# A change to a kernel

A Trainium2 kernel in Tile for eight cores. Each change is traced through the code before it is run; then its result is given, and at the end why.

## The inputs

From the reference program:

~~~python
kernel_name = 'mk_seq_postln_d1_jaxref_r4_3f31a7'
_drawn_inputs = setup_float32
def setup_float32(seed: int=0):
    np.random.seed(seed)
    _w = jnp.asarray
    def _L0_attn_setup():
        import math
        import jax, jax.numpy as jnp
        import numpy as np
        NUM_HEADS = 32
        HIDDEN = 1024
        HEAD_DIM = HIDDEN // NUM_HEADS
        NEG_INF = -1e+30
        def _alibi_slopes(n: int) -> jnp.ndarray:
            cp2 = 2 ** math.floor(math.log2(n))
            base = 2.0 ** (-2.0 ** (-(math.log2(cp2) - 3)))
            slopes = base ** np.arange(1, cp2 + 1, dtype=np.float64)
            if cp2 != n:
                extra_base = 2.0 ** (-2.0 ** (-(math.log2(2 * cp2) - 3)))
                rem = min(cp2, n - cp2)
                extra = extra_base ** np.arange(1, 1 + 2 * rem, 2, dtype=np.float64)
                slopes = np.concatenate([slopes, extra])
            return jnp.asarray(slopes, dtype=jnp.float32)
        key = jax.random.key(0)
        k1, k2, k3 = jax.random.split(key, 3)
        B, S = (2, 512)
        hidden_states = jax.random.normal(k1, (B, S, HIDDEN), dtype=jnp.float32)
        Wqkv = jax.random.normal(k2, (HIDDEN, NUM_HEADS * HEAD_DIM + 2 * HEAD_DIM), dtype=jnp.float32) * 0.02
        Wo = jax.random.normal(k3, (HIDDEN, HIDDEN), dtype=jnp.float32) * 0.02
        return {'hidden_states': hidden_states, 'Wqkv': Wqkv, 'Wo': Wo}
    _L0_attn_in = _L0_attn_setup()
    def _L0_ffn_setup():
        import jax, jax.numpy as jnp
        import numpy as np
        GROUP_SIZE = 128
        QMAX = 7.0
        QMIN = -8.0
        def quantize_dequantize(w):
            out_f, in_f = w.shape
            wg = w.reshape(out_f, in_f // GROUP_SIZE, GROUP_SIZE)
            absmax = jnp.max(jnp.abs(wg), axis=-1, keepdims=True)
            scale = absmax / QMAX
            safe_scale = jnp.where(scale > 0, scale, 1.0)
            q = jnp.clip(jnp.round(wg / safe_scale), QMIN, QMAX)
            wq = q * scale
            return wq.reshape(out_f, in_f)
        key = jax.random.key(0)
        k1, k2, k3 = jax.random.split(key, 3)
        B, S, D_IN, D_OUT = (4, 512, 1024, 1024)
        x = jax.random.normal(k1, (B, S, D_IN), dtype=jnp.float32)
        weight = jax.random.normal(k2, (D_OUT, D_IN), dtype=jnp.float32) * 0.02
        bias = jax.random.normal(k3, (D_OUT,), dtype=jnp.float32) * 0.02
        return {'x': x, 'weight': weight, 'bias': bias}
    _L0_ffn_in = _L0_ffn_setup()
    _d = {'L0_attn_hidden_states': _L0_attn_in['hidden_states'], 'L0_attn_Wqkv': _L0_attn_in['Wqkv'], 'L0_attn_Wo': _L0_attn_in['Wo'], 'L0_ffn_weight': _L0_ffn_in['weight'], 'L0_ffn_bias': _L0_ffn_in['bias']}
    _x0 = _d['L0_attn_hidden_states']
    _d['L0_attn_hidden_states'] = jax.random.normal(jax.random.fold_in(jax.random.key(0), 1), (4, 1024, 1024), dtype=_x0.dtype)
    del _x0
    return _d
def setup_float32(seed=0):
    import zlib
    import numpy as np
    out = dict(_drawn_inputs(seed))
    spreads = {}
    factors = {'L0_ffn_bias': 3.407}
    for name, (base, spread) in spreads.items():
        noise = np.random.default_rng([zlib.crc32(name.encode()), seed]).standard_normal(out[name].shape)
        drawn = base * np.exp(spread * noise) if base else spread * noise
        out[name] = jnp.asarray(drawn.astype(out[name].dtype))
    for name, factor in factors.items():
        out[name] = (out[name] * factor).astype(out[name].dtype)
    return out
def setup_inputs():
    return {k: jnp.asarray(v).astype(jnp.bfloat16) for k, v in setup_float32(0).items()}
~~~

## The kernel

This version passes the check below. Parts that the changes do not touch are left out, as marked.

~~~python
import math
import ml_dtypes
import numpy as np
import concourse.bass as bass
from concourse import mybir
from concourse.libnrt import PhysicalAddress, get_dma_mask_from_physical, logical_to_physical_core_id
AF = mybir.ActivationFunctionType
ALU = mybir.AluOpType
AX = mybir.AxisListType
ET = mybir.EngineType
BF = mybir.dt.bfloat16
F32 = mybir.dt.float32
I32 = mybir.dt.int32
H = 1024
NHEAD = 32
D = 32
EPS = 1e-5
MAGIC = 12582912.0
NAUG = 1
NREL = 3
TINY = 1e-37
def input_shard_spec():
    return {}
def _slopes():
    base = 2.0 ** (-(2.0 ** (-(math.log2(NHEAD) - 3))))
    return base ** np.arange(1, NHEAD + 1, dtype=np.float64)
def _split(v, n):
    out, rem = [], np.asarray(v, np.float64)
    for _ in range(n):
        p = rem.astype(np.float32).astype(ml_dtypes.bfloat16)
        out.append(p)
        rem = rem - p.astype(np.float64)
    return out
# ... lines 34 to 78 left out
def _distance():
    p = np.arange(128)[:, None]
    return (np.arange(2048)[None, :] - 1024 - p).astype(np.float32)
def _exact(tc, ins, out, dist_d, id_d):
# ... lines 83 to 91 left out
    ):
        ident = wp.tile([128, 128], BF, name="x_id")
        nc.sync.dma_start(out=ident[:], in_=id_d[:, :])
        wq = wp.tile([128, 8, H + 64], BF, name="x_wq")
        nc.sync.dma_start(out=wq[:], in_=wqkv[:, :].rearrange("(t p) n -> p t n", p=128))
        wos = wp.tile([128, 8, H], BF, name="x_wo")
        nc.sync.dma_start(out=wos[:], in_=wo[:, :].rearrange("(t p) n -> p t n", p=128))
        bb = wp.tile([128, H], BF, name="x_bb")
        nc.sync.dma_start(out=bb[:], in_=bias[None, :].broadcast_to([128, H]))
        dist = wp.tile([128, 2048], F32, name="x_dist")
        nc.sync.dma_start(out=dist[:], in_=dist_d[:, :])
        neg = wp.tile([128, 2048], F32, name="x_neg")
        nc.vector.tensor_scalar(out=neg[:], in0=dist[:], scalar1=0.0, scalar2=-1e30, op0=ALU.is_gt, op1=ALU.mult)
        epst = wp.tile([128, 1], F32, name="x_eps")
        nc.vector.memset(epst[:], EPS)
        wall = wp.tile([128, 8, H], BF, name="x_wall")
        wk4 = wp.tile([128, 8, 4, 32], BF, name="x_wk4")
        nc.vector.tensor_copy(wk4[:], wq[:, :, None, H:H + 32].broadcast_to([128, 8, 4, 32]))
        def transpose8(dst, src):
            tp = pg.tile([128, 8, 128], BF, name="x_tp", tag="g")
            for t in range(8):
                nc.tensor.transpose(tp[:, t, :], src[:, 128 * t:128 * t + 128], ident[:])
            nc.vector.tensor_copy(dst, tp[:])
        for o in range(8):
            w = wk.tile([128, 8, 128], BF, name="x_w")
            nc.sync.dma_start(out=w[:], in_=wf[128 * o:128 * o + 128, :].rearrange("p (g i) -> p g i", g=8))
            sc = wk.tile([128, 8], F32, name="x_sc")
            nc.vector.tensor_reduce(out=sc[:], in_=w[:], axis=AX.X, op=ALU.max, apply_absolute_value=True)
            nc.vector.tensor_scalar(out=sc[:], in0=sc[:], scalar1=1.0 / 7.0, scalar2=None, op0=ALU.mult)
            sf = wk.tile([128, 8], F32, name="x_sf")
# ... lines 122 to 124 left out
            wd = wk.tile([128, 8, 128], F32, name="x_wd", tag="x_f32")
# ... lines 126 to 130 left out
        xT = wp.tile([128, 8, H], BF, name="x_xT")
        kT = wp.tile([128, H], BF, name="x_kT")
        v = wp.tile([128, 8, 32], BF, name="x_v")
        qT = wp.tile([128, 8, 128], BF, name="x_qT")
        def norm(r):
            bs = wk.tile([128, 2, 6], F32, name="x_bs")
            for hh in range(2):
                nc.vector.bn_stats(bs[:, hh, :], r[:, 512 * hh:512 * hh + 512])
            ag = wk.tile([128, 2], F32, name="x_ag")
            nc.vector.bn_aggr(ag[:], bs[:].rearrange("p a b -> p (a b)"))
            rs = wk.tile([128, 1], F32, name="x_rs")
            nc.scalar.activation(rs[:], ag[:, 1:2], AF.Sqrt, bias=epst[:, 0:1])
            nc.vector.reciprocal(rs[:], rs[:])
            nc.vector.tensor_scalar(out=r[:], in0=r[:], scalar1=ag[:, 0:1], scalar2=rs[:, 0:1], op0=ALU.subtract, op1=ALU.mult)
        with tc.For_i(0, 4, 1) as b:
            xt = wk.tile([128, H], BF, name="x_xt")
# ... lines 147 to 149 left out
            for hh in range(2):
                kp = pg.tile([128, 512], F32, name="x_kp", tag="g")
# ... lines 152 to 154 left out
            for kb in range(8):
                vp = pg.tile([128, 32], F32, name="x_vp", tag="g")
# ... lines 157 to 159 left out
            with tc.For_i(0, 1024, 128) as q0:
                xc = wk.tile([128, H], BF, name="x_xc")
                nc.sync.dma_start(out=xc[:], in_=x[bass.ds(b, 1), bass.ds(q0, 128), :])
                xcT = wk.tile([128, 8, 128], BF, name="x_xcT")
                transpose8(xcT[:], xc)
                for g in range(8):
                    qp = pg.tile([128, 128], F32, name="x_qp", tag="g")
# ... lines 167 to 169 left out
                dq = wk.tile([128, H], F32, name="x_dq")
                nc.vector.tensor_copy(dq[:], dist[:, bass.ds(1024 - q0, H)])
                nq = wk.tile([128, H], F32, name="x_nq")
                nc.vector.tensor_copy(nq[:], neg[:, bass.ds(1024 - q0, H)])
                at = wk.tile([128, H], BF, name="x_at")
                for h in range(NHEAD):
                    g, r = divmod(h, 4)
                    sl = slice(32 * r, 32 * r + 32)
                    sp = ps.tile([128, 2, 512], F32, name="x_s")
                    for hh in range(2):
                        nc.tensor.matmul(sp[:, hh, :], qT[sl, g, :], kT[sl, 512 * hh:512 * hh + 512], start=True, stop=True)
                    s = wk.tile([128, H], F32, name="x_s32", tag="x_f32")
                    nc.vector.scalar_tensor_tensor(out=s[:], in0=dq[:], scalar=float(slope[h]), in1=sp[:].rearrange("p a b -> p (a b)"), op0=ALU.mult, op1=ALU.add)
                    nc.vector.tensor_tensor(out=s[:], in0=s[:], in1=nq[:], op=ALU.add)
                    m = wk.tile([128, 3], F32, name="x_m")
                    nc.vector.tensor_reduce(out=m[:, 0:1], in_=s[:], axis=AX.X, op=ALU.max)
                    nc.vector.tensor_scalar(out=m[:, 1:2], in0=m[:, 0:1], scalar1=-1.0, scalar2=None, op0=ALU.mult)
                    e = wk.tile([128, H], BF, name="x_e")
                    nc.scalar.activation(e[:], s[:], AF.Exp, bias=m[:, 1:2], accum_out=m[:, 2:3])
                    eT = wk.tile([128, 8, 128], BF, name="x_eT")
                    transpose8(eT[:], e)
                    op = pg.tile([128, 32], F32, name="x_o", tag="g")
# ... lines 192 to 195 left out
                aT = wk.tile([128, 8, 128], BF, name="x_aT")
                transpose8(aT[:], at)
                r = wk.tile([128, H], F32, name="x_r")
                for hh in range(2):
                    rp = pg.tile([128, 512], F32, name="x_rp", tag="g")
# ... lines 201 to 204 left out
                y = wk.tile([128, H], BF, name="x_y")
                nc.vector.tensor_copy(y[:], r[:])
                transpose8(xcT[:], y)
                for hh in range(2):
                    up = pg.tile([128, 512], F32, name="x_up", tag="g")
# ... lines 210 to 217 left out
def kernel(tc, ins, outs):
# ... lines 219 to 233 left out
    SC = D ** -0.5
# ... lines 235 to 241 left out
    ):
        xo = [wp.tile([128, H], BF, name=f"xo{j}") for j in range(4)]
        xv = x.rearrange("b (c two) h -> b c two h", two=2)
        wkv = wp.tile([128, 8, 64], BF, name="wkv")
        wq = wp.tile([128, 8, H], BF, name="wq")
        wos = wp.tile([128, 8, H], BF, name="wos")
        ident = wp.tile([128, 128], BF, name="ident")
        ptab = wp.tile([128, 256], BF, name="ptab")
        am = wp.tile([128, NAUG, 512], BF, name="am")
        NG, NR = NHEAD - 4 * NREL, 4 * (NREL - NAUG)
        ew = wp.tile([128, 8 * (NG + NR)], F32, name="ew")
        eh = ew[:, 0:8 * NG].rearrange("p (k h) -> p k h", k=8)
        er = ew[:, 8 * NG:].rearrange("p (k h) -> p k h", k=8)
        rcz = wp.tile([128, 4, NR, 2], F32, name="rcz")
        vh = wp.tile([128, 8, NG, 33], BF, name="vh")
        sel = wp.tile([128, 8], F32, name="sel")
        wsh = wk.tile([128, 8, 128], BF, name="wsh", tag="rq")
        bb = wp.tile([128, H], BF, name="bb")
# ... lines 260 to 271 left out
        ones = wp.tile([128, 1], BF, name="ones")
        nc.vector.memset(ones[:], 1.0 / H)
        epst = wp.tile([128, 1], F32, name="epst")
        nc.vector.memset(epst[:], EPS)
        dum = wp.tile([128, 1], F32, name="dum")
        nc.vector.memset(dum[:], 1.0)
        nc.scalar.activation(dum[:], dum[:], AF.Exp)
        def rsqrt(y, v):
            e = nc.gpsimd
            yi, t = y.bitcast(I32), wk.tile([128, 2], F32, name="nwt", bufs=3)
            e.tensor_scalar(out=yi, in0=v.bitcast(I32), scalar1=-0.5, scalar2=float(0x5F3759DF), op0=ALU.mult, op1=ALU.add)
            e.tensor_scalar(out=t[:, 1:2], in0=v, scalar1=-0.5, scalar2=None, op0=ALU.mult)
            for _ in range(2):
                e.tensor_scalar(out=t[:, 0:1], in0=y, scalar1=y, scalar2=t[:, 1:2], op0=ALU.mult, op1=ALU.mult)
                e.tensor_scalar(out=y, in0=t[:, 0:1], scalar1=1.5, scalar2=y, op0=ALU.add, op1=ALU.mult)
        gt = wp.tile([128, 128], F32, name="gt")
        rcs = wp.tile([128, 4, NHEAD], F32, name="rcs")
        flags = wp.tile([128, 8, 16], BF, name="flags")
        mine = wp.tile([128, 16], BF, name="mine")
        nc.gpsimd.memset(mine[:], 0.0)
        one = wp.tile([128, 1], BF, name="one")
        nc.gpsimd.memset(one[:], 1.0)
        c128 = wp.tile([128, 1], F32, name="c128")
        nc.gpsimd.memset(c128[:], 128.0)
        vv = wp.tile([128, 8, 32], BF, name="vv")
        krv = wk.tile([128, 8, 64], BF, name="krv", tag="rT")
        wall = wp.tile([128, 8, 8, 128], BF, name="wall")
        every = [wp.tile([128, 8, H], BF, name=f"every{j}") for j in range(4)]
        fin = xo
        xT = wp.tile([128, 8, 512], BF, name="xT")
        kt = wp.tile([128, 8, 128], BF, name="kt")
        va = wp.tile([128, 8, 33], BF, name="va")
        qt = [wp.tile([128, 512], BF, name=f"qt{g}") for g in range(8)]
        NP = 3
        pt = [wp.tile([128, 4, H], BF, name=f"pt{i}") for i in range(NP)]
# ... lines 307 to 309 left out
        with tc.collective(replica_groups=[list(range(8))], shared_outs=[krv[:], vv[:], wall[:], flags[:]] + [e[:] for e in every], sems=30) as cc, tc.manual_schedule(engines={ET.PE, ET.DVE, ET.Activation}):
            k_sem, w_sem, v_sem = cc.sems[0], cc.sems[1], cc.sems[6]
            wz = wk.tile([128, 512], BF, name="wz", tag="at")
            nc.vector.memset(wz[:], 0.0)
            wps = pss.tile([128, 512], F32, name="wps", tag="s")
            for i in range(8):
                nc.tensor.matmul(wps[:], wz[:, 0:128], wz[:], start=True, stop=True)
            wk4 = wk.tile([128, 8, 4, 32], BF, name="wk4", tag="aT")
            nc.vector.tensor_copy(wk4[:], wkv[:, :, None, 0:32].broadcast_to([128, 8, 4, 32]))
            kvp = {i: pss.tile([128, 256], F32, name=f"kvp{i}", tag="s") for i in (1, 0)}
            def kvproj(j):
                for t in range(8):
                    nc.tensor.matmul(kvp[j // 2][:, 128 * (j % 2):128 * (j % 2) + 128], wk4[:, t, :, :].rearrange("p a b -> p (a b)"), xT[:, t, 128 * j:128 * j + 128], start=(j % 2 == 1 and t == 0), stop=(t == 7), skip_group_check=True)
            def vproj(b0, b1):
                vps = psg.tile([64, 8, 32], F32, name="vps", tag="gen")
                for kb in range(b0, b1):
                    for t in range(8):
                        nc.tensor.matmul(vps[:, kb, :], xT[:, t, 64 * kb:64 * kb + 64], wkv[:, t, 32:64], start=(kb == b0 and t == 0), stop=(t == 7), skip_group_check=True)
                nc.vector.tensor_copy(vv[0:64, b0:b1, :], vps[:, b0:b1, :])
            kto = wk.tile([128, 8, 64], BF, name="kto", tag="rT")
            def keys(b0):
                o, i = kto[:, b0:b0 + 4, :], kvp[b0 // 4][:].rearrange("p (a b) -> p a b", a=4)
                if b0:
                    nc.scalar.activation(o, i, AF.Copy, scale=SC)
                else:
                    nc.vector.tensor_scalar(out=o, in0=i, scalar1=SC, scalar2=None, op0=ALU.mult)
            last = None
            for k, j in enumerate((3, 2, 1, 0)):
                tp = psg.tile([128, 8, 128], BF, name="tp", tag="gen")
                tp2 = tp if k < 3 else pss.tile([128, 8, 128], BF, name="tp2", tag="s")
# ... lines 340 to 353 left out
            qp0 = psg.tile([128, 128], F32, name="qp0", tag="gen")
# ... lines 355 to 369 left out
            def values():
                vproj(4, 8)
                for arm in tc.SwitchCoreId([ET.Pool], n=128):
                    dst = PhysicalAddress.from_phys(logical_to_physical_core_id(arm.logical ^ 1))
                    mask = get_dma_mask_from_physical(arm.pa.phys, dst.phys)
                    n = bin(get_dma_mask_from_physical(dst.phys, arm.pa.phys)).count("1")
                    cc.remote_dma(vv[64:128], vv[0:64], remote_sem=v_sem, pid=dst.pnc, routing_id=dst.rid, dma_engine_mask=mask)
                    cc.wait_inc(v_sem, n, acquire=[vv[64:128]])
                nc.gpsimd.tensor_copy(va[:, :, 0:32], vv[:])
                for kb, n in ((0, 3), (3, 3), (6, 2)):
                    vrel(3, kb, n)
            def vr(j, kb):
                if j == 3:
                    a, o = xo[kb // 3], 34 * NR * (kb % 3)
                    return a[:, o:o + 34 * NR]
                t, o = (kb, 256 + 34 * NR) if j == 1 else (kb + 6, 256) if j == 0 else (kb, 256)
                return wq[:, t, o:o + 34 * NR]
            def vrel(j, kb, n):
                if j == 3:
                    o = xo[kb // 3][:, 0:34 * NR * n].rearrange("p (b x) -> p b x", b=n)
                else:
                    t, c = (kb, 256 + 34 * NR) if j == 1 else (kb + 6, 256) if j == 0 else (kb, 256)
                    o = wq[:, t:t + n, c:c + 34 * NR]
                o = o.rearrange("p b (h d) -> p b h d", h=NR)
                e = kb + 6 - 2 * j
                nc.gpsimd.tensor_tensor(out=o[:, :, :, 0:33], in0=va[:, kb:kb + n, None, :].broadcast_to([128, n, NR, 33]), in1=er[:, e:e + n, :, None].broadcast_to([128, n, NR, 33]), op=ALU.mult)
                nc.gpsimd.memset(o[:, :, :, 33:34], 1.0)
            def vweights(j, g, r, kb):
                if g < NAUG:
                    return va[:, kb, :]
                if g < NREL:
                    h = 4 * (g - NAUG) + r
                    return vr(j, kb)[:, 34 * h:34 * h + 34]
                return vh[:, kb, 4 * (g - NREL) + r, :]
# ... lines 404 to 407 left out
            def late_loads():
                nc.gpsimd.tensor_copy(wq[:, 0:1, 768:769], vv[:, 0:1, 0:1])
                nc.sync.dma_start(out=wq[:, :, 768:1024], in_=wqv[:, :, 768:1024])
                nc.gpsimd.tensor_copy(wos[:, 0:1, 0:1], vv[:, 0:1, 0:1])
                nc.sync.dma_start(out=wos[:], in_=wo[:, :].rearrange("(t p) n -> p t n", p=128))
                nc.sync.dma_start(out=gt[:], in_=gt_d[bass.ds(par, 1), :, :])
                nc.sync.dma_start(out=bb[:], in_=bf_[None, :].broadcast_to([128, H]))
            def qproj(g, c0, c1):
                st = {}
                def piece(t0, t1):
                    if t0 == 0:
                        st["qp"] = psg.tile([128, c1 - c0], F32, name="qp", tag="gen")
                    for t in range(t0, t1):
                        nc.tensor.matmul(st["qp"][:], wq[:, t, 128 * g:128 * g + 128], xT[:, t, c0:c1], start=(t == 0), stop=(t == 7))
                    if t1 == 8:
                        nc.vector.tensor_copy(qt[g][:, c0:c1], st["qp"][:])
                return lambda: piece(0, 4), lambda: piece(4, 8)
            def vheads(g):
                h0 = 4 * (g - NREL)
                nc.gpsimd.tensor_tensor(out=vh[:, :, h0:h0 + 4, :], in0=va[:, :, None, :].broadcast_to([128, 8, 4, 33]), in1=eh[:, :, h0:h0 + 4, None].broadcast_to([128, 8, 4, 33]), op=ALU.mult)
            def wprep():
                amx = wk.tile([128, 8], F32, name="amx", bufs=1)
                scl = wk.tile([128, 8], F32, name="scl", bufs=1)
                saf = wk.tile([128, 8], F32, name="saf", bufs=1)
                wf32 = wk.tile([128, 8, 128], F32, name="wf32", tag="u")
                ws = wk.tile([128, 2], F32, name="ws", bufs=1)
                idw = wk.tile([128, 8, 128], F32, name="idw", tag="u")
                wc = wk.tile([128, 8, 128], BF, name="wc", tag="aT")
                wT = wk.tile([128, H], BF, name="wT", tag="rT")
                def top(h=0):
                    nc.vector.tensor_reduce(out=amx[:, 4 * h:4 * h + 4], in_=wsh[:, 4 * h:4 * h + 4, :], axis=AX.X, op=ALU.max, apply_absolute_value=True)
                def scales():
                    top(1)
                    nc.vector.tensor_scalar(out=scl[:], in0=amx[:], scalar1=1.0 / 7.0, scalar2=None, op0=ALU.mult)
                    nc.vector.tensor_scalar(out=saf[:], in0=scl[:], scalar1=0.0, scalar2=None, op0=ALU.is_le)
                    nc.vector.tensor_tensor(out=saf[:], in0=saf[:], in1=scl[:], op=ALU.add)
                    nc.vector.reciprocal(saf[:], saf[:])
                    nc.gpsimd.tensor_tensor(out=wf32[:], in0=wsh[:], in1=saf[:, :, None].broadcast_to([128, 8, 128]), op=ALU.mult)
                def rounds():
                    nc.vector.tensor_scalar(out=wf32[:], in0=wf32[:], scalar1=MAGIC, scalar2=MAGIC, op0=ALU.add, op1=ALU.subtract)
                def clips():
                    nc.vector.tensor_scalar(out=wf32[:], in0=wf32[:], scalar1=7.0, scalar2=-8.0, op0=ALU.min, op1=ALU.max)
                    nc.gpsimd.tensor_tensor(out=wf32[:], in0=wf32[:], in1=scl[:, :, None].broadcast_to([128, 8, 128]), op=ALU.mult)
                    nc.gpsimd.tensor_tensor(out=idw[:], in0=ident[:, None, :].broadcast_to([128, 8, 128]), in1=sel[:, :, None].broadcast_to([128, 8, 128]), op=ALU.mult)
                part = wk.tile([128, 512], F32, name="part", tag="rq")
                def sums():
                    w = wf32[:].rearrange("p a b -> p (a b)")
                    nc.gpsimd.tensor_tensor(out=part[:], in0=w[:, 0:512], in1=w[:, 512:1024], op=ALU.add)
                    for k in (256, 128, 64):
                        nc.gpsimd.tensor_tensor(out=part[:, 0:k], in0=part[:, 0:k], in1=part[:, k:2 * k], op=ALU.add)
                def mean():
                    nc.vector.tensor_reduce(out=ws[:, 0:1], in_=part[:, 0:64], axis=AX.X, op=ALU.add)
                    nc.vector.tensor_scalar(out=ws[:, 0:1], in0=ws[:, 0:1], scalar1=1.0, scalar2=-1.0 / H, op0=ALU.add, op1=ALU.mult)
                def centre(h):
                    sl = slice(4 * h, 4 * h + 4)
                    nc.vector.scalar_tensor_tensor(out=wc[:, sl, :], in0=wf32[:, sl, :], scalar=ws[:, 0:1], in1=idw[:, sl, :], op0=ALU.add, op1=ALU.add)
                def share():
                    wtp = psg.tile([128, 8, 128], BF, name="wtp", tag="gen")
                    for t in range(8):
                        nc.tensor.transpose(wtp[:, t, :], wc[:, t, :], ident[:])
                    nc.vector.tensor_copy(wT[:], wtp[:].rearrange("p a b -> p (a b)"))
                    inc = cc.remote_dma_broadcast_einops(wall[:].rearrange("p r i o -> p r (i o)"), wT[:], remote_sem=w_sem, repeat="R p f -> S p R f")
                    cc.wait_inc(w_sem, inc, acquire=[wall[:]])
                return top, scales, rounds, clips, sums, mean, lambda: centre(0), lambda: centre(1), share
            npt = [0]
            def attention(j, g, at):
                P = pt[npt[0] % NP]
# ... lines 475 to 484 left out
                def scores(u, col):
                    n = sum(b[2] for b in u)
                    sp = [pss.tile([128, 2, 512], F32, name="sp", tag="s") for _ in range(2)]
# ... lines 488 to 500 left out
                def pvs(b0, b1):
                    if b0 == 0:
                        st["t"] = psg.tile([128, 280], F32, name="pv", tag="gen")
# ... lines 504 to 520 left out
                def mask():
                    nc.vector.tensor_tensor(out=P[:, :, 64:192], in0=P[:, :, 64:192], in1=ptab[:, None, 0:128].broadcast_to([128, 4, 128]), op=ALU.mult)
# ... lines 523 to 528 left out
            def attention20(g, at):
                P = pt[npt[0] % NP]
# ... lines 531 to 535 left out
                def pieces(blocks):
                    sp = [pss.tile([128, 2, 512], F32, name="sp", tag="s") for _ in range(2)]
                    o = 0
                    for j, kb, c0, w in blocks:
                        c = 128 * j + c0
                        for r in range(4):
                            nc.tensor.matmul(sp[r // 2][:, r % 2, o:o + w], kt[32 * r:32 * r + 32, kb, :], qt[g][32 * r:32 * r + 32, c:c + w], start=(o == 0), stop=(g >= NAUG), skip_group_check=True)
                        if g < NAUG:
                            for r in range(4):
                                nc.tensor.matmul(sp[r // 2][:, r % 2, o:o + w], ptab[32 * r:32 * r + 5, 128:256], am[32 * r:32 * r + 5, g, c - 64 * kb:c - 64 * kb + w], start=False, stop=True, skip_group_check=True)
                        o += w
                    return sp
                def scores1():
                    sp = pieces([(0, 1, 64, 64), (0, 0, 0, 128), (2, 5, 64, 64), (2, 4, 0, 128)])
                    for a in range(2):
                        nc.scalar.activation(Pv[:, 2 * a:2 * a + 2, 0:2, 64:256], sp[a][:, :, 0:384].rearrange("p h (s c) -> p h s c", c=192), AF.Exp)
                def scores2():
                    sp = pieces([(2, kb, 0, 128) for kb in (3, 2, 1, 0)])
                    for a in range(2):
                        nc.scalar.activation(P[:, 2 * a:2 * a + 2, 512:1024], sp[a][:], AF.Exp)
                def mask():
                    nc.vector.tensor_tensor(out=Pv[:, :, 0:2, 64:192], in0=Pv[:, :, 0:2, 64:192], in1=ptab[:, None, None, 0:128].broadcast_to([128, 4, 2, 128]), op=ALU.mult)
                def pvs(bs):
                    if bs[0][0] == 0:
                        st["t"] = psg.tile([128, 280], F32, name="pv0", tag="gen")
# ... lines 561 to 578 left out
                    (scores2, None, lambda: pvs([(1, 3, 512), (1, 2, 640), (1, 1, 768), (1, 0, 896)])),
                ], P
            hooks, late = [], []
            def store(j):
                base = {0: 6, 1: 14, 2: 21}.get(j)
                for arm in tc.SwitchCoreId([ET.Pool, ET.SP], n=128):
                    r = arm.logical % 8
                    if r != 0:
                        dst = PhysicalAddress.from_phys(logical_to_physical_core_id(arm.logical - r))
                        mask = get_dma_mask_from_physical(arm.pa.phys, dst.phys)
                        cc.remote_dma(every[j][:, r, :], fin[j][:], remote_sem=cc.sems[2 + j] if base is None else cc.sems[base + r], pid=dst.pnc, routing_id=dst.rid, dma_engine_mask=mask)
                    else:
                        n = [bin(get_dma_mask_from_physical(logical_to_physical_core_id(arm.logical + d), arm.pa.phys)).count("1") for d in range(8)]
                        for s in range(8):
                            if s and base is not None:
                                cc.wait_inc(cc.sems[base + s], n[s], acquire=[every[j][:, s, :]])
                            elif s == 1:
                                cc.wait_inc(cc.sems[2 + j], sum(n[1:]), acquire=[every[j][:]])
                            ov = out[s // 2].rearrange("(c two) h -> c two h", two=2)
                            nc.sync.dma_start(out=ov[128 * j:128 * j + 128, s % 2, :], in_=fin[j][:] if s == 0 else every[j][:, s, :])
            def post(j, at):
                st = {}
                def tr():
                    tp = psg.tile([128, 8, 128], BF, name="atp", tag="gen")
                    for t in range(8):
                        nc.tensor.transpose(tp[:, t, :], at[:, t, :], ident[:])
                    st["aT"] = wk.tile([128, 8, 128], BF, name="aT")
                    nc.vector.tensor_copy(st["aT"][:], tp[:])
                    st["rT"] = wk.tile([128, 8, 128], BF, name="rT")
                    st["rq"] = wk.tile([128, 8, 128], BF, name="rq")
                def wo_b(ho):
                    if ho % 4 == 0:
                        st["rp"] = pss.tile([128, 4, 128], F32, name="rp", tag="s") if late else psg.tile([128, 4, 128], F32, name="rp", tag="gen")
                    rp = st["rp"]
                    for t in range(8):
                        nc.tensor.matmul(rp[:, ho % 4, :], wos[:, t, 128 * ho:128 * ho + 128], st["aT"][:, t, :], start=(t == 0), stop=(t == 7), skip_group_check=True)
                    if ho % 4 == 3:
                        sl = slice(ho - 3, ho + 1)
                        nc.vector.tensor_tensor(out=st["rT"][:, sl, :], in0=rp[:], in1=xT[:, sl, 128 * j:128 * j + 128], op=ALU.add)
                        eng = nc.gpsimd if ho == 3 else nc.vector
                        eng.tensor_tensor(out=st["rq"][:, sl, :], in0=st["rT"][:, sl, :], in1=st["rT"][:, sl, :], op=ALU.mult)
                def stats(sp_=None):
                    if sp_ is None:
                        if not late:
                            hooks.append(stats)
                            return
                        sp_ = pss.tile([128, 2], F32, name="stp", tag="s")[:]
                    for k, src in enumerate((st["rT"], st["rq"])):
                        for t in range(8):
                            nc.tensor.matmul(sp_[:, k:k + 1], src[:, t, :], ones[:], start=(bool(late) and k == 0 and t == 0), stop=(t == 7), skip_group_check=True)
                    mv = wk.tile([128, 2], F32, name="mv")
                    nc.vector.tensor_copy(mv[:], sp_)
                    v = wk.tile([128, 4], F32, name="vv")
                    e = nc.vector if late else nc.gpsimd
                    e.tensor_scalar(out=v[:, 0:1], in0=mv[:, 0:1], scalar1=mv[:, 0:1], scalar2=mv[:, 1:2], op0=ALU.mult, op1=ALU.subtract)
                    if late:
                        nc.scalar.activation(v[:, 2:3], v[:, 0:1], AF.Sqrt, bias=epst[:, 0:1], scale=-1.0)
                    else:
                        e.tensor_scalar(out=v[:, 1:2], in0=v[:, 0:1], scalar1=-1.0, scalar2=EPS, op0=ALU.mult, op1=ALU.add)
                        rstd = wk.tile([128, 1], F32, name="rstd")
                        rsqrt(rstd[:], v[:, 1:2])
                        e.tensor_tensor(out=v[:, 2:3], in0=v[:, 1:2], in1=rstd[:], op=ALU.mult)
                    e.tensor_scalar(out=v[:, 3:4], in0=v[:, 0:1], scalar1=-EPS, scalar2=EPS * EPS, op0=ALU.mult, op1=ALU.add)
                    st["v"] = v
                    st["u"] = wk.tile([128, 2, 512], F32, name="u")
                    st["bs"] = wk.tile([128, 2, 6], F32, name="bs")
                def ffn_q(q):
                    hh = q // 4
                    if q % 4 == 0:
                        st["up", hh] = pss.tile([128, 512], F32, name="up", tag="s") if late else psg.tile([128, 512], F32, name="up", tag="gen")
                    up = st["up", hh]
                    for t in range(2 * (q % 4), 2 * (q % 4) + 2):
                        nc.tensor.matmul(up[:], st["rT"][:, t, :], wall[:, 4 * hh:4 * hh + 4, t, :], start=(t == 0), stop=(t == 7))
                    if q % 4 == 3:
                        nc.vector.scalar_tensor_tensor(out=st["u"][:, hh, :], in0=bb[:, 512 * hh:512 * hh + 512], scalar=st["v"][:, 2:3], in1=up[:], op0=ALU.mult, op1=ALU.add)
                        later.append(lambda: nc.vector.bn_stats(st["bs"][:, hh, :], st["u"][:, hh, :]))
                def ln():
                    ag = wk.tile([128, 2], F32, name="ag")
                    nc.vector.bn_aggr(ag[:], st["bs"][:].rearrange("p a b -> p (a b)"))
                    w = wk.tile([128, 3], F32, name="w3")
                    e = nc.vector if late else nc.gpsimd
                    if late:
                        nc.scalar.activation(w[:, 0:1], ag[:, 1:2], AF.Sqrt, bias=st["v"][:, 3:4])
                        nc.vector.reciprocal(w[:, 1:2], w[:, 0:1])
                    else:
                        e.tensor_tensor(out=w[:, 0:1], in0=ag[:, 1:2], in1=st["v"][:, 3:4], op=ALU.add)
                        rsqrt(w[:, 1:2], w[:, 0:1])
                    e.tensor_scalar(out=w[:, 2:3], in0=ag[:, 0:1], scalar1=-1.0, scalar2=w[:, 1:2], op0=ALU.mult, op1=ALU.mult)
                    st["w"] = w
                def norm():
                    w = st["w"]
                    if not late:
                        nc.gpsimd.tensor_scalar(out=fin[j][:], in0=st["u"][:].rearrange("p a b -> p (a b)"), scalar1=w[:, 1:2], scalar2=w[:, 2:3], op0=ALU.mult, op1=ALU.add)
                        return
                    nc.scalar.activation(fin[j][:], st["u"][:].rearrange("p a b -> p (a b)"), AF.Identity, bias=w[:, 2:3], scale=w[:, 1:2])
                def send():
                    store(j)
                wo_ = [lambda q=q: wo_b(q) for q in range(8)]
                ff = [lambda q=q: ffn_q(q) for q in range(8)]
                return tr, wo_, ff, stats, ln, norm, send, st
            def judge():
                e = nc.gpsimd
                f = rcs[:].rearrange("p a b -> p (a b)")
                e.tensor_copy(rcs[:, :, 4 * NAUG:4 * NREL], rcz[:, :, :, 0])
                lost = wk.tile([128, 4, NR], F32, name="lost", bufs=1)
                e.tensor_scalar(out=lost[:], in0=rcz[:, :, :, 0], scalar1=1e5 * TINY, scalar2=None, op0=ALU.mult)
                e.tensor_tensor(out=lost[:], in0=lost[:], in1=rcz[:, :, :, 1], op=ALU.subtract)
                e.tensor_scalar(out=lost[:], in0=lost[:], scalar1=0.0, scalar2=None, op0=ALU.is_le)
                c = wk.tile([128, 3, 128], F32, name="cmp", tag="at")
                e.tensor_tensor(out=c[:, 0, :], in0=f, in1=gt[:], op=ALU.mult)
                e.tensor_scalar(out=c[:, 0, :], in0=c[:, 0, :], scalar1=1e20, scalar2=None, op0=ALU.is_le)
                e.tensor_scalar(out=c[:, 1, :], in0=f, scalar1=1e-30, scalar2=None, op0=ALU.is_ge)
                e.tensor_scalar(out=c[:, 2, :], in0=f, scalar1=1e30, scalar2=None, op0=ALU.is_le)
                e.tensor_tensor(out=c[:, 0, :], in0=c[:, 0, :], in1=c[:, 1, :], op=ALU.mult)
                h = c[:, 0, :].rearrange("p (a b) -> p a b", a=4)[:, :, 4 * NAUG:4 * NREL]
                e.tensor_tensor(out=h, in0=h, in1=lost[:], op=ALU.mult)
                cb = wk.tile([128, 128], BF, name="cb", bufs=1)
                e.tensor_tensor(out=cb[:], in0=c[:, 0, :], in1=c[:, 2, :], op=ALU.mult)
                return cb
            def gather(cb):
                cp = psg.tile([128, 1], F32, name="cp", tag="gen")
                nc.tensor.matmul(cp[:], cb[:], one[:], start=True, stop=True)
                nc.scalar.activation(mine[:, 0:1], cp[:], AF.Identity, bias=c128[:, 0:1], scale=-1.0)
                inc = cc.remote_dma_broadcast_einops(flags[:], mine[:], remote_sem=cc.sems[14], repeat="R p f -> S p R f")
                cc.wait_inc(cc.sems[14], inc, acquire=[flags[:]])
            def verdict():
                fs = wk.tile([128, 1], BF, name="fs", bufs=1)
                with nc.allow_low_precision("counts"):
                    nc.vector.tensor_reduce(out=fs[:], in_=flags[:], axis=AX.XY, op=ALU.max)
                fp = psg.tile([1, 1], F32, name="fp", tag="gen")
                nc.tensor.matmul(fp[:], fs[:], one[:], start=True, stop=True)
                fi = wk.tile([1, 1], I32, name="fi", bufs=1)
                nc.vector.tensor_copy(fi[:], fp[:])
                return nc.values_load(fi[0:1, 0:1], min_val=0, max_val=16384)
            def tail(j, st, extra):
                rT, rq = st["rT"], st["rq"]
                ups = [pss.tile([128, 512], F32, name="up1", tag="s") for _ in range(3)]
                cols = [(0, 512), (512, 768), (768, 1024)]
                v = wk.tile([128, 4], F32, name="vv")
                mv = wk.tile([128, 2], F32, name="mv")
                u = wk.tile([128, H], F32, name="u")
                bs = wk.tile([128, 3, 6], F32, name="bs0")
                def ffn(q, t0, t1):
                    c0, c1 = cols[q]
                    for t in range(t0, t1):
                        nc.tensor.matmul(ups[q][:, 0:c1 - c0], rT[:, t, :], wall[:, c0 // 128:c1 // 128, t, :], start=(t == 0), stop=(t == 7))
                def evac(q):
                    c0, c1 = cols[q]
                    nc.vector.scalar_tensor_tensor(out=u[:, c0:c1], in0=bb[:, c0:c1], scalar=v[:, 2:3], in1=ups[q][:, 0:c1 - c0], op0=ALU.mult, op1=ALU.add)
                def bn(q):
                    c0, c1 = cols[q]
                    nc.vector.bn_stats(bs[:, q, :], u[:, c0:c1])
                ffn(0, 0, 4)
                ffn(1, 0, 4)
                sp_ = psg.tile([128, 2], F32, name="stp1", tag="gen")
                for k, src in enumerate((rT, rq)):
                    for t in range(8):
                        nc.tensor.matmul(sp_[:, k:k + 1], src[:, t, :], ones[:], start=(k == 0 and t == 0), stop=(t == 7), skip_group_check=True)
                nc.vector.tensor_copy(mv[:], sp_[:])
                nc.vector.scalar_tensor_tensor(out=v[:, 0:1], in0=mv[:, 0:1], scalar=mv[:, 0:1], in1=mv[:, 1:2], op0=ALU.mult, op1=ALU.subtract)
                nc.scalar.activation(v[:, 2:3], v[:, 0:1], AF.Sqrt, bias=epst[:, 0:1], scale=-1.0)
                nc.vector.tensor_scalar(out=v[:, 3:4], in0=v[:, 0:1], scalar1=-EPS, scalar2=EPS * EPS, op0=ALU.mult, op1=ALU.add)
                ffn(0, 4, 8)
                evac(0)
                ffn(1, 4, 8)
                extra()
                bn(0)
                evac(1)
                ffn(2, 0, 8)
                evac(2)
                bn(1)
                bn(2)
                ag = wk.tile([128, 2], F32, name="ag")
                nc.vector.bn_aggr(ag[:], bs[:].rearrange("p a b -> p (a b)"))
                w = wk.tile([128, 3], F32, name="w3")
                nc.scalar.activation(w[:, 0:1], ag[:, 1:2], AF.Sqrt, bias=v[:, 3:4])
                nc.vector.reciprocal(w[:, 1:2], w[:, 0:1])
                nc.vector.scalar_tensor_tensor(out=w[:, 2:3], in0=ag[:, 0:1], scalar=-1.0, in1=w[:, 1:2], op0=ALU.mult, op1=ALU.mult)
                nc.scalar.activation(fin[j][:, 512:1024], u[:, 512:1024], AF.Identity, bias=w[:, 2:3], scale=w[:, 1:2])
                nc.vector.tensor_scalar(out=fin[j][:, 0:512], in0=u[:, 0:512], scalar1=ag[:, 0:1], scalar2=w[:, 1:2], op0=ALU.subtract, op1=ALU.mult)
                store(j)
            fill = []
            def slot():
                for f in fill.pop(0) if fill else []:
                    f()
            stream, box = [], {}
            for j in (3, 1, 20):
                for g in range(8):
                    def unit(j=j, g=g):
                        if g == 0:
                            box[j] = wk.tile([128, 8, 128], BF, name="at") if j < 20 else wq[:, :, 0:256].rearrange("p g (c d) -> p c g d", c=2)
                        return (attention20(g, box[j]) if j == 20 else attention(j, g, box[j])), box[j]
                    stream.append((j, g, unit))
            wprep_ = wprep()
            fill = [[f] for k in range(3, 6) for f in qproj(k, 0, 512)] + [list(qproj(6, 384, 512))] + [[f] for f in qproj(1, 0, 384)] + [list(qproj(7, 384, 512))] + [[f] for k in (2, 6, 7) for f in qproj(k, 0, 384)]
            fill[1] += [lambda: vheads(3)]
            fill[2] += [lambda: vheads(4)]
            fill[5] += [lambda: vheads(5)]
            fill[7] += [lambda: vheads(6)]
            fill[8] += [lambda: vheads(7)]
            after = dict(zip((1, 2, 4, 5, 6, 9, 10, 11, 14), wprep_))
            def back(v):
                if n[0] == 0:
                    v[1]()
                if pend and pend[0][1] is not None:
                    pend[0][1]()
                slot()
                v[2]()
                while later:
                    later.pop(0)()
                n[0] += 1
                if n[0] in after:
                    after[n[0]]()
                if v[3] is not None:
                    v[3]()
            n, pend, later, left = [0], [], [], []
            for j, g, unit in stream:
                (steps, P), at = unit()
                for si, (s_, mask_, pv_) in enumerate(steps):
                    s_()
                    if (j, g, si) == (3, 0, 0):
                        vproj(0, 4)
                    if (j, g, si) == (3, 1, 0):
                        for f in qproj(0, 0, 384):
                            f()
                    if (j, g, si) == (3, 0, 1):
                        values()
                        late_loads()
                        for f in qproj(1, 384, 512) + qproj(2, 384, 512):
                            f()
                    fin_ = None
                    if g == 7 and si == len(steps) - 1 and j < 20:
                        def fin_(j=j, at=at):
                            tr, wo_, ff, stats, ln, norm, send, _ = post(j, at)
                            if j == 3:
                                vrel(1, 0, 4)
                                vrel(2, 0, 6)
                                vrel(0, 0, 2)
                                fill.extend([[tr], wo_[0:1], wo_[1:3], wo_[3:4], wo_[4:6], wo_[6:8], [stats], ff[0:2], ff[2:4], ff[4:6], ff[6:8], [ln], [norm, send]])
                            else:
                                more = [[tr], wo_[0:2], wo_[2:3], wo_[3:5], wo_[5:6], wo_[6:8], [stats], ff[0:2], ff[2:3], ff[3:4]]
                                k = len(fill) - 2
                                fill[k] = fill[k] + more[0]
                                fill[k + 1] = fill[k + 1] + more[1]
                                fill.extend(more[2:])
                                left.extend([ff[4:8], [ln, norm, send]])
                    pend.append((s_, mask_, pv_, fin_))
                    if len(pend) == 3:
                        back(pend.pop(0))
            nc.scalar.activation(dum[:], P[:, 0, 64:65], AF.Sqrt)
            def run(fs):
                for f in fs:
                    f()
            def flush():
                run(later)
                later.clear()
            tr0, wo0, ff0, stats0, ln0, norm0, send0, _ = post(0, box[20][:, 0])
            tr2, wo2, _, _, _, _, _, st2 = post(2, box[20][:, 1])
            while fill:
                slot()
                flush()
            late.append(1)
            run(left[0][0:1] + [pend[0][2], pend[1][2]] + left[0][1:3] + [tr0] + left[0][3:])
            flush()
            cb = judge()
            run(left[1][0:1] + wo0[0:4] + [tr2] + wo0[4:8] + left[1][1:] + ff0[0:2] + ff0[4:6] + [stats0] + ff0[2:4] + ff0[6:8])
            flush()
            run([ln0, norm0, send0] + wo2)
            tail(2, st2, lambda: gather(cb))
            unsafe = verdict()
    with tc.If(unsafe > 0):
        _exact(tc, ins, out, dist_d, id_d)
~~~

## The check

Each version is built for the chip and then run in the instruction-level simulator with its race detector on. The run must end, and the outputs must be finite and agree with the reference within bounds. A version can fail by a data race, a semaphore race, a deadlock, NaN or inf, wrong values, a read of memory that it has not written, or a refusal by the build. The simulator fills memory that was never written with NaN and refuses most reads of bytes that still belong to an earlier tile. Tile gives a tile its slot at its first write; tiles of one tag take their slots in the order in which the code first writes them, while other ready work may be reordered; a deadlock over slots is found when the kernel is built. The race detector takes semaphore waits and drains, with what follows from them, as order. Queue order serves between TensorE's matmuls and transposes, except in the row-tile case below; on another engine it does not order a compute instruction's write after an earlier compute instruction's read, whatever the distance. It also counts as data races, when nothing orders them, two engines on one PSUM bank and 32-partition quadrant, reads included; two matmuls from different row tiles of one tiling mode into one bank and quadrant; and two Pool instructions in which different Q7 cores both read or both write the same 16 partitions, the cores being counted from each operand's start partition. A wait on an engine's compute instruction covers its earlier compute instructions. Most reads of SBUF or PSUM bytes last written under another tensor's name are refused, padding included.

## Change 1, to the kernel above

~~~diff
--- before.py
+++ after.py
@@ -776,7 +776,7 @@
             fill[5] += [lambda: vheads(5)]
             fill[7] += [lambda: vheads(6)]
             fill[8] += [lambda: vheads(7)]
-            after = dict(zip((1, 2, 4, 5, 6, 9, 10, 11, 14), wprep_))
+            after = dict(zip((1, 2, 4, 5, 7, 12, 13, 14, 16), wprep_))
             def back(v):
                 if n[0] == 0:
                     v[1]()
~~~

### Trace

1. The diff has one hunk, which rewrites the key tuple of `after`. Old keys are 1,2,4,5,6,9,10,11,14; new keys are 1,2,4,5,7,12,13,14,16. The callbacks are `top, scales, rounds, clips, sums, mean, centre(0), centre(1), share`. Affected: `sums` 6→7, `mean` 9→12, `centre` 10,11→13,14, `share` 14→16. Buffers: `part` (tag rq), `ws`, `wc` (tag aT), `wT` (tag rT), `wtp` (PSUM tag gen), `wall`, `w_sem`.

2. Do all nine callbacks still run? Nine distinct keys are zipped with nine functions, in unchanged relative order. `back` does `n[0] += 1` and runs `after[n[0]]()` once per step. `attention`'s step list is left out, but `(j, g, si) == (3, 0, 1)` is a hook used for `values()`, and P holds 1024 columns against 512 per score tile. That suggests two steps per unit of j=3, so 16 in all. With the units of j=1 and j=20 (at least one step each) there are 32 or more, less the two left in `pend`. Key 16 is reached.

3. Does `share` still precede the reader of `wall`? Initial `fill` holds 6+1+2+1+6 = 16 entries, for n=1..16. On two steps per unit, the j=3 `fin_` belongs to step 16, and inside that `back` the line `after[n[0]]()` stands before `v[3]()`. So `share` is traced first; then `fin_` extends `fill`. `tr` falls on trip 17, `wo_[3:4]` on 20, `stats` on 23 and `ff[0:2]` on 24. `cc.wait_inc(w_sem, inc, acquire=[wall[:]])` therefore precedes the first read by eight trips, and more steps per unit would only add distance.

4. Could a tag's first-write order change into a cycle?
 - aT: `wk4`, then `wc` at 13, then the post tile at 17. `wc`'s last readers are the transposes at 16, ahead of 17 on the PE queue.
 - rT: `krv`, `kto`, `wT` at 16, then the post rT at 20.
 - rq: `wsh`, `part` at 7 (last read at 12), post rq at 20.
 - u: `wf32` and `idw` are last read at 14; post u is first written at 25.

 Every order matches the former one, and each old tile's last reader is issued before the post tile. The pool line with `bufs` is left out; one slot or two, these orders form no cycle.

5. What about PSUM tag gen at trip 16? By hand: trip 15 runs `fill[14]`, the first half of qproj(7,0,384), which takes a gen slot for `qp`; then `pvs` of (3,7) takes `pv`. Trip 16 runs the second half, which ends in `nc.vector.tensor_copy(qt[g][:, c0:c1], st["qp"][:])`, then `pvs` again, then drains `later`, then `share`. So `wtp` comes after `qp` is closed. At the old trip 14, `fill[13]` was the second half of qproj(6), the same parity. An odd trip would have left `qp` half accumulated, at 11, 13 or 15; 16 does not. The end of `pvs` is left out, but (3,7,1) is the unit's last step, just as (3,6,1) was at 14.

6. Are the values of the chain ready in time? `mean` reads `part[:, 0:64]` after `sums` (7<12); `centre` reads `ws` (12<13), plus `wf32` and `idw` from `clips` at 5; `share` reads `wc` (14<16). Pool to DVE, DVE to PE and PE to DVE are cross-engine edges, for which Tile generates the semaphores.

7. Does Pool now block on `w_sem` ahead of work another core needs? After `share`, `fin_` issues `vrel(1,0,4)`, `vrel(2,0,6)` and `vrel(0,0,2)`, the first needed by the j=1 pvs from trip 17. If those queue behind the wait, they need every core's broadcast, which needs its trip-16 transposes. Those precede trip-17 pvs on PE, and `wT`'s DVE copy precedes that trip's DVE work. Thus no core needs its own `vrel` to send; no cycle. The `wq` columns `vrel` overwrites were last read as weights by the qprojs, all issued by trip 16.

8. Do semaphores or Pool halves collide? `w_sem` is `cc.sems[1]`, used by `share` alone; store uses 5, 7..13, 15..21 and flags use 14. The Pool compute instructions moved are `sums`, all from partition 0 over 128 partitions, so core k keeps its own 16 partitions.

9. Weighing: no fault was found. The riskiest access is the `wall` read in `ffn_q` at trip 24, closed by `share`'s acquire at trip 16, ahead of `v[3]()` in the same `back`. The forecast is that the version passes with the same arithmetic at a later time.

Verdict before the run: it passes the check (chance of passing: 94 in 100).

### Result

The version passed the check.

## Why change 1 passed

A near version deadlocked:

~~~text
concourse.bass_interp.DeadlockException: Deadlock detected!
Tile wtp_1954 (needed by I-1955, InstMatmult from kernel.py::467) is waiting for a slot of tag 'gen' of pool 'ps_g' (bufs=2); all of that tag's slots are held by pv_1937, qp_1932.
If the tiles on a line above must be live at the same time, raise bufs= for their tag or give some of them another tag.
Core 0, ins I-1956, InstMatmult from kernel.py::467 deadlocked waiting for instruction I-1955, InstMatmult from kernel.py::467 to start in instruction I-1956
Core 0, ins I-1957, InstMatmult from kernel.py::467 deadlocked waiting for instruction I-1955, InstMatmult from kernel.py::467 to start in instruction I-1957
[cut]
~~~

From that version to this one:

~~~diff
--- before.py
+++ after.py
@@ -777,5 +777,5 @@
             fill[7] += [lambda: vheads(6)]
             fill[8] += [lambda: vheads(7)]
-            after = dict(zip((1, 2, 4, 5, 7, 12, 13, 14, 15), wprep_))
+            after = dict(zip((1, 2, 4, 5, 7, 12, 13, 14, 16), wprep_))
             def back(v):
                 if n[0] == 0:
~~~

The easiest place to break was `share`, which takes a PSUM tile of tag `gen` for `wtp`. The near version's message gives that tag `bufs=2`, with both slots held by `pv_1937` and `qp_1932`.

`back` runs `slot()`, then `v[2]()`, then `after[n[0]]()`, so trip n uses `fill[n-1]`. `fill[14]` and `fill[15]` are the two halves of `qproj(7, 0, 384)`. At trip 15 the first half opens `qp`. Its only release follows `if t1 == 8:`, namely `nc.vector.tensor_copy(qt[g][:, c0:c1], st["qp"][:])`, which is traced on trip 16.

With `share` at 15, the `wtp` transposes stand ahead of the matmuls that finish `qp`, and `tc.manual_schedule(engines={ET.PE, ...})` keeps PE in written order. With `pv` in the other slot, the build finds the cycle. The message does not say which `qproj` owns `qp_1932`, but by the printed `fill` only the one of trip 15 is half done at that point.

Key 16 puts `share` after the second half, so `qp` has been read out and a slot comes free even if `pv` were still open. `share` also still precedes the first read of `wall`, at trip 24. The slot rule comes from the check and the message, the order from the code.

On a chip. No chip run of this version is shown, and a pass in the simulator leaves that open.

The trace in hindsight. The forecast was right. Step 5 decided it: "An odd trip would have left `qp` half accumulated" is, for trip 15, what the near run shows.

Step 4 is false in "one slot or two, these orders form no cycle". Tag `u` needs at least two slots, since `wf32` is read at trip 14 while `idw`, first written at trip 5, is live too.

Step 8 is false in "store uses 5, 7..13, 15..21": `store(2)` has base 21, so 22..28 belong to it as well. None of these is `cc.sems[1]`.

Step 7 asks about a blocking wait; `cc.wait_inc` by default executes nothing and holds no engine. Its "from trip 17" is one unit early: that trip's unit has g of 0, for which `vweights` returns `va`, not a slice that `vrel` writes.

Steps 2 and 5 rested on the left-out step list and end of `pvs`. The pass settles that key 16 builds.

To carry over. When a callback that takes a PSUM slot is moved among trips of a software pipeline kept in written order, list which tiles of that tag are open at the new trip, especially one whose accumulation is split over two trips, and compare with `bufs`.
